# A change to a kernel

A Trainium2 kernel in Tile. Each change is traced through the code before it is run; then its result is given, and at the end why.

## The inputs

The reference program's inputs, by name, type and shape:

~~~text
L0_attn_x: float32 [32, 256, 128]
L0_attn_norm_gamma: float32 [128]
L0_attn_norm_beta: float32 [128]
L0_attn_in_w: float32 [128, 768]
L0_attn_in_b: float32 [768]
L0_attn_conv_w: float32 [256, 1, 3]
L0_attn_conv_b: float32 [256]
L0_attn_A_log: float32 [256, 64]
L0_attn_B_p: float32 [256, 64]
L0_attn_C_p: float32 [256, 64]
L0_attn_D_p: float32 [256]
L0_attn_out_w: float32 [256, 128]
L0_attn_out_b: float32 [128]
L0_ffn_gate_w: float32 [16, 128]
L0_ffn_Wg: float32 [16, 256, 128]
L0_ffn_Wu: float32 [16, 256, 128]
L0_ffn_Wd: float32 [16, 128, 256]
L0_ffn_Ws_g: float32 [256, 128]
L0_ffn_Ws_u: float32 [256, 128]
L0_ffn_Ws_d: float32 [128, 256]
L1_attn_qkv_w: float32 [128, 384]
L1_attn_qkv_b: float32 [384]
L1_attn_gate_w: float32 [128, 128]
L1_attn_gate_b: float32 [128]
L1_attn_ln_g: float32 [128]
L1_attn_ln_b: float32 [128]
L1_ffn_gate_w: float32 [128, 8]
L1_ffn_gate_b: float32 [8]
L1_ffn_w1: float32 [8, 128, 512]
L1_ffn_b1: float32 [8, 512]
L1_ffn_w2: float32 [8, 512, 128]
L1_ffn_b2: float32 [8, 128]
L1_ffn_ws1: float32 [128, 512]
L1_ffn_bs1: float32 [512]
L1_ffn_ws2: float32 [512, 128]
L1_ffn_bs2: float32 [128]
L2_attn_W_dq: float32 [128, 32]
L2_attn_W_uq: float32 [32, 128]
L2_attn_W_dkv: float32 [128, 32]
L2_attn_W_uk: float32 [32, 128]
L2_attn_W_uv: float32 [32, 128]
L2_attn_W_o: float32 [128, 128]
L2_ffn_base_W: float32 [128, 128]
L2_ffn_base_b: float32 [128]
L2_ffn_shared_A: float32 [16, 128]
L2_ffn_shared_B: float32 [128, 16]
L2_ffn_routed_A: float32 [6, 16, 128]
L2_ffn_routed_B: float32 [6, 128, 16]
L2_ffn_router_W: float32 [6, 128]
L2_ffn_router_b: float32 [6]
L3_attn_W_in: float32 [128, 128]
L3_attn_b_in: float32 [128]
L3_attn_W_out: float32 [128, 128]
L3_attn_b_out: float32 [128]
L3_attn_decay: float32 []
L3_attn_mix: float32 []
L3_ffn_in_proj_w: float32 [384, 128]
L3_ffn_in_proj_b: float32 [384]
L3_ffn_out_proj_w: float32 [128, 128]
L3_ffn_out_proj_b: float32 [128]
L3_ffn_ln1_g: float32 [128]
L3_ffn_ln1_b: float32 [128]
L3_ffn_ln2_g: float32 [128]
L3_ffn_ln2_b: float32 [128]
L3_ffn_w_group: float32 [128, 4]
L3_ffn_b_group: float32 [4]
L3_ffn_w_expert: float32 [4, 128, 2]
L3_ffn_b_expert: float32 [4, 2]
L3_ffn_w1: float32 [8, 128, 256]
L3_ffn_b1: float32 [8, 256]
L3_ffn_w2: float32 [8, 256, 128]
L3_ffn_b2: float32 [8, 128]
~~~

## The kernel

This version passes the check below. Parts that the changes do not touch are left out, as marked.

~~~python
import itertools
from contextlib import ExitStack
import numpy as np
import concourse.bass as bass
import concourse.tile as tile
from concourse import mybir
from concourse.masks import make_identity
F32 = mybir.dt.float32
BF16 = mybir.dt.bfloat16
F32R = mybir.dt.float32r
AF = mybir.ActivationFunctionType
ALU = mybir.AluOpType
AX = mybir.AxisListType
PSUM = bass.MemoryType.PSUM
DRAM = bass.MemoryType.DRAM
P = 128
NB, SEQ, D = 32, 256, 128
NT = NB * SEQ // P
# ... lines 19 to 21 left out
class Ctx:
# ... lines 23 to 41 left out
    def pool(self, es, name, bufs=1, space=None):
        kw = {} if space is None else {"space": space}
        return es.enter_context(self.tc.tile_pool(name=name, bufs=bufs, **kw))
# ... lines 45 to 76 left out
        hi, mid, out = (pool.tile(shape, BF16, name=f"{n}_{name}") for n in ("hi", "mid", "rows"))
# ... lines 78 to 85 left out
    def second_biases(self, pool, dst, name):
# ... lines 87 to 91 left out
        rows = self.split(pool, t, self.parts(pool, 3), name)
# ... lines 93 to 125 left out
    def causal(self, pool, name="tri"):
# ... lines 127 to 134 left out
    def beaten(self, pool, v):
# ... lines 136 to 138 left out
        half = n // 2
        for at in (0, half):
# ... lines 141 to 157 left out
    def to_channels(self, dst, pp, wk, stats, affine=None):
# ... lines 159 to 171 left out
class Norm:
# ... lines 173 to 184 left out
    def take(self, src, lo, hi):
        for j in range(lo, hi):
            self.nc.vector.bn_stats(self.st[:, j, :], src[:, j, :])
# ... lines 188 to 190 left out
    def steps(self, lo, hi):
# ... lines 192 to 237 left out
class Slots:
    GROUP, WIDE, NE = 256, D + 2, 8
    ROOM = NT * P + GROUP
    def __init__(self, K, es, tag, ranks):
        self.K, self.tag, self.ranks = K, tag, ranks
# ... lines 243 to 245 left out
        self.rows = dram.tile([self.count, self.WIDE], F32, name=f"{tag}_rows")
        self.back = dram.tile([self.count + ranks * NT * P, D], F32, name=f"{tag}_back")
    def fill(self, pool):
# ... lines 249 to 253 left out
        rows = self.rows.rearrange("(c p n) w -> c p n w", p=P, n=n)
# ... lines 255 to 261 left out
    def begin(self, pool, most):
# ... lines 263 to 281 left out
        self.steps = pool.tile([P, n], F32, name="steps")
# ... lines 283 to 296 left out
    def places(self, pool, bank, picks, out):
# ... lines 298 to 311 left out
        before, total = (
# ... lines 313 to 316 left out
        nc.tensor.matmul(before, self.first, taken, start=True, stop=True)
        nc.tensor.matmul(total, self.every, taken, start=True, stop=True)
# ... lines 319 to 329 left out
        slot = new("slot").rearrange("p (e n) -> p e n", e=NE)
# ... lines 331 to 338 left out
            s = pool.tile([P, most], F32, name="place")[:, 0:n]
# ... lines 340 to 378 left out
        self.K.tc.declare_no_dep(ins, group=key, reason="rows that differ")
# ... lines 380 to 390 left out
    def experts(self, w_all, expert, start, F, act):
        K, tag = self.K, self.tag
        nc = K.nc
        N, FC = self.GROUP // P, F // P
# ... lines 395 to 397 left out
        with ExitStack() as ps:
            gp = K.pool(ps, tag + "g", 4)
            wp = K.pool(ps, tag + "gw", 3)
# ... lines 401 to 404 left out
            def fetch(g):
# ... lines 406 to 419 left out
                place = gp.tile([P, N], mybir.dt.uint32, name="place")
# ... lines 421 to 427 left out
            def rise(g):
                w, xT = state[g][0], state[g][-1]
                h = wp.tile([P, FC, N * P], F32, name="h")
                for c in range(0, FC, 2):
                    hp = ph.tile([P, 2, N * P], F32, name="hp")
# ... lines 433 to 443 left out
            def fall(g):
                w, xs, place, b2, _, h = state.pop(g)
# ... lines 446 to 472 left out
def l0_attn(K):
    nc, ins = K.nc, K.ins
    DI, NS, KW = 256, 64, 384
    GC = 4
    with ExitStack() as es:
# ... lines 478 to 483 left out
        wk = K.pool(es, "a0w", 2)
# ... lines 485 to 496 left out
        R = 12
# ... lines 498 to 559 left out
        def impulse(h):
            kp = pk.tile([P, P // GC, E], F32, name="kp")
            rows = slice(64 * h, 64 * h + 64)
# ... lines 563 to 571 left out
            qs = slice(h * P // GC, (h + 1) * P // GC)
# ... lines 573 to 577 left out
            for i in range(GC):
                dst = bass.AP(
# ... lines 580 to 605 left out
        py = K.pool(es, "a0py", 2, PSUM)
# ... lines 607 to 652 left out
        def respond(c, g):
            yp = py.tile([P, 2, SEQ], F32, name="yp")
            for q in range(2):
                tz = fetched.pop((c, g, q))
                for h in range(2):
                    for i in range(GC):
                        rows = slice(32 * i, 32 * i + 32)
                        to = SEQ if h == 0 else P
# ... lines 661 to 753 left out
def l0_ffn(K):
    nc, ins = K.nc, K.ins
    NE, CAP, F = 16, 32, 256
    ES = NE * CAP
    norm = K.norm_of_x
    with ExitStack() as es:
# ... lines 760 to 798 left out
        for slots in (K.slots1, K.slots3):
# ... lines 800 to 809 left out
        with ExitStack() as ts:
            xp = K.pool(ts, "f0x", 1)
            wk = K.pool(ts, "f0w", 2)
# ... lines 813 to 932 left out
            def take(b, picks):
                xg = px.tile([P, ES], F32, name="xg")
                for h in range(2):
                    nc.tensor.matmul(
                        xg, xn[:, 2 * b + h, :], picks[h], start=h == 0, stop=h == 1
                    )
                nc.scalar.copy(
                    xs[:, :, b].rearrange("p g a s -> p g (a s)"),
                    xg.rearrange("p (g n) -> p g n", g=4),
                )
# ... lines 943 to 978 left out
        with ExitStack() as ps:
# ... lines 980 to 982 left out
            late = None
# ... lines 984 to 990 left out
            for e in range(NE):
                wg, wu, _ = experts[e]
                for hb in range(2):
# ... lines 994 to 1005 left out
                    late = (e, hb, h)
# ... lines 1007 to 1010 left out
        with ExitStack() as ps:
# ... lines 1012 to 1044 left out
            late = []
# ... lines 1046 to 1052 left out
def layer1(K):
    nc, ins = K.nc, K.ins
    NE, F = 8, 512
    FC, CHUNK = F // P, 16
    LONG = 2 * F + FC + D
    S = K.slots1
    before, after = K.norm_of_x, K.next_norm()
# ... lines 1060 to 1066 left out
    with ExitStack() as es:
        sp = K.pool(es, "l1", 1)
        xnT = sp.tile([P, NBLK, 512], F32, name="xnT")
        row = sp.tile([P, NT, S.WIDE], F32, name="row")
# ... lines 1071 to 1076 left out
        wq, wkk, wv, wg = (w[:, i * D : (i + 1) * D] for i in range(4))
# ... lines 1078 to 1106 left out
        active, ready, turned, logits, hold = [], [], [], {}, {}
        def settle(lo):
            hi = lo + CHUNK
            for _ in after.steps(lo, hi):
                yield
            nc.vector.scalar_tensor_tensor(
                nmr[:, lo:hi], after.mean[:, lo:hi], -1.0, after.r[:, lo:hi], ALU.mult, ALU.mult
            )
            yield
            for j in range(lo, hi):
                nc.scalar.activation(
                    row[:, j, 0:D], K.x[:, j, :], AF.Identity, bias=nmr[:, j : j + 1],
                    scale=after.r[:, j : j + 1],
                )
                if j % 4 == 3:
                    ready.append(j // 4)
                yield
# ... lines 1124 to 1155 left out
        def choose(lo):
# ... lines 1157 to 1186 left out
            yield from S.places(rw, lambda: hold.pop(lo), picks, slots)
# ... lines 1188 to 1190 left out
            w0 = row[:, lo:hi, D + 1]
# ... lines 1192 to 1195 left out
            for i in range(2):
                S.belongs(row, lo, n, i)
                if i == 1:
                    nc.gpsimd.tensor_copy(w0, weight[:, lo:hi])
                for j in range(lo, hi):
                    S.send(slots[i][:, j - lo : j - lo + 1], row[:, j, :])
            yield
        def go(g):
            ahead = [a for a in active if a[1] is not None][:1]
            if hold.get(g[1]) is True or (g[1] is not None and g not in ahead):
                return
            word = next(g[0], g)
            if word is g:
                active.remove(g)
            elif word == "PE":
                hold[g[1]] = True
        def beside(pt, pl, n):
            gate(pt, pl)
            for _ in range(n):
                for g in list(active):
                    go(g)
        qs = ExitStack()
        pt = K.pool(qs, "l1pt", 1, PSUM)
        pl = K.pool(qs, "l1pl", 1, PSUM)
        with ExitStack() as at:
            wk = K.pool(at, "l1w", 2)
# ... lines 1222 to 1226 left out
            with ExitStack() as ps:
                pp = K.pool(ps, "l1pp", 2, PSUM)
                pk = K.pool(ps, "l1pk", 2, PSUM)
                K.to_channels(xnT, pp, wk, (before.mean, before.r2), affine=(gamma, beta))
                for blk in range(NBLK):
# ... lines 1232 to 1235 left out
                    sg = wk.tile([P, 512], F32, name="sg")
                    nc.scalar.activation(sg, gp, AF.Sigmoid, bias=bg)
                    nc.vector.scalar_tensor_tensor(kg[:, blk, :], kp, bk, sg, ALU.add, ALU.mult)
# ... lines 1239 to 1243 left out
            def first(blk):
                qp = pq.tile([P, 512], F32, name="qp")
                nc.tensor.matmul(qp, wq, xnT[:, blk, :], start=True, stop=True)
# ... lines 1247 to 1250 left out
                for i in range(4):
                    nc.tensor.matmul(
                        vp[:, i, :], xnT[:, blk, i * P : (i + 1) * P], wv, start=False, stop=i == 3
                    )
                q, k, qr, qm, km = (
                    wk.tile([P, 512], F32, name=n) for n in ("q", "k", "qr", "qm", "km")
                )
                kb, v = kg[:, blk, :], vs[blk % 3]
                nc.scalar.activation(km, kb, AF.Relu, scale=-1.0)
                nc.scalar.activation(k, km, AF.Exp, scale=-1.0)
                nc.scalar.activation(qm, qp, AF.Relu, bias=nbq, scale=-1.0)
                nc.scalar.activation(qr, qp, AF.Relu, bias=bq)
# ... lines 1263 to 1265 left out
                held[blk] = q, k, v, kb
            def second(blk):
                q, k, v, _ = held[blk]
                a_of = []
                for b in range(2):
                    c = b * SEQ
                    t = pa.tile([P, 3, P], F32, name="at")
# ... lines 1273 to 1279 left out
                    a = wk.tile([P, 3, P], F32, name=f"a{b}")
                    nc.vector.tensor_mul(a, t, mask)
                    a_of.append(a)
                held[blk] = a_of, v
            def third(blk):
                a_of, v = held.pop(blk)
                den = wk.tile([P, 4], F32, name="den")
                outs = []
                for b in range(2):
                    o = po.tile([P, 2, D + 1], F32, name="o")
                    for h, tiles in ((0, ((0, 0),)), (1, ((1, 0), (2, 1)))):
                        for n, (i, sh) in enumerate(tiles):
# ... lines 1292 to 1296 left out
                    outs.append(o)
                nc.vector.reciprocal(den, den)
                for i in range(4):
                    j = 4 * blk + i
                    nc.vector.scalar_tensor_tensor(
                        K.x[:, j, :], outs[i // 2][:, i % 2, 0:D], den[:, i : i + 1], K.x[:, j, :],
                        ALU.mult, ALU.add,
                    )
                after.take(K.x, 4 * blk, 4 * blk + 4)
                if (4 * blk + 4) % CHUNK == 0:
                    active.append((settle(4 * blk + 4 - CHUNK), None))
            with K.tc.manual_schedule(
                engines={nc.tensor.engine, nc.scalar.engine, nc.vector.engine}
            ):
                for n in range(NBLK + 2):
# ... lines 1312 to 1315 left out
                    if n < NBLK:
                        first(n)
                        _, k, _, kb = held[n]
                        nc.vector.scalar_tensor_tensor(k, kb, 0.0, k, ALU.max, ALU.add)
                    beside(pt, pl, 10)
# ... lines 1321 to 1323 left out
        with ExitStack() as ps:
            hw = K.pool(ps, "l1h", 2)
            ph = K.pool(ps, "l1ph", 3, PSUM)
            po = K.pool(ps, "l1po2", 2, PSUM)
            h_of = {}
            def rise(blk):
                h = h_of[blk] = hw.tile([P, FC, 512], F32, name="h")
                for c in range(FC):
                    hp = ph.tile([P, 512], F32, name="hp")
                    nc.tensor.matmul(
                        hp, shared[:, c * P : (c + 1) * P], xnT[:, blk, :], start=True, stop=True
                    )
                    b1 = 2 * F + c
                    nc.scalar.activation(h[:, c, :], hp, AF.Gelu, bias=shared[:, b1 : b1 + 1])
            def fall(blk):
                h = h_of.pop(blk)
# ... lines 1340 to 1354 left out
            ):
                for n in range(NBLK + 1):
# ... lines 1357 to 1360 left out
                    beside(pt, pl, 14)
                assert not (active or ready or turned)
                nc.scalar.copy(w_all[0:3, :, 2 * F + FC :], b2[:, 0:NE, :])
                S.finish(rw, LONG, expert, start)
        qs.close()
        S.experts(w_all, expert, start, F, AF.Gelu)
HEADS, HD = 16, 8
PAIRS = HEADS // 2
TURNS = HEADS // 4
ONE = HD
LEAD = 7
# ... lines 1372 to 1378 stand in the diff
    zero, one = K.consts[:, 0:1], K.consts[:, 1:2]
    def slots(v):
        return v.rearrange("p h m (s c) -> p (h m) s c", s=3)[:, :, 0:3:2, :]
    for v in val:
        nc.scalar.copy(
            v.rearrange("p h m c -> p (h m c)"), zero.to_broadcast([P, 2 * PAIRS * 48])
        )
        nc.scalar.copy(
            slots(v)[:, :, :, ONE], one.unsqueeze(2).to_broadcast([P, 2 * PAIRS, 2])
        )
        yield
    keys = [sp.tile([P, PAIRS, SEQ], F32R, name=f"k{i}") for i in range(RING)]
    qs = [sp.tile([P, PAIRS, SEQ], F32R, name=f"q{i}") for i in range(RING)]
    for k, q in zip(keys, qs):
        for t, v in ((k, one), (q, zero)):
            nc.scalar.copy(t, v.unsqueeze(2).to_broadcast([P, PAIRS, SEQ]))
            yield
    nh = 3 if causal else 4
    used = nh * P
    spans = [(0, P), (P, used)] if causal else [(0, SEQ), (SEQ, used)]
    hide = {}
    if causal:
# ... lines 1401 to 1407 left out
        with ExitStack() as ts:
# ... lines 1409 to 1423 left out
            late = tp.tile([2, SEQ], F32, name="late")
            for t, keep, fill in ((below, 1.0, 0.0), (late, 0.0, NEG)):
# ... lines 1426 to 1430 left out
            for k, q in zip(keys, qs):
                for j in range(2):
                    at = H * j + 4 * HD
                    for to, t in ((q, below), (k, late)):
                        nc.sync.dma_start(
                            to[at : at + 2].bitcast(F32),
                            t.unsqueeze(1).to_broadcast([2, PAIRS, SEQ]),
# ... lines 1438 to 1445 left out
            yield
    yield
    xp = K.pool(es, tag + "x", 2)
    hp = K.pool(es, tag + "h", 2)
    wp = K.pool(es, tag + "w", 2)
    ep = K.pool(es, tag + "e", 8)
    dp = K.pool(es, tag + "d", 3, DRAM)
    ps = K.pool(es, tag + "ps", 3, PSUM)
    pt = K.pool(es, tag + "pt", 3, PSUM)
# ... lines 1455 to 1460 stand in the diff
        x = x_of.pop(b)
        for h in range(2):
            nc.tensor.transpose(t[:, h * P : (h + 1) * P], x[:, h, :], K.ident)
        xT_of[b] = xp.tile([P, SEQ], F32, name="xT")
        nc.scalar.copy(xT_of[b], t)
        if bias is not None:
            y = dst[:, 2 * b : 2 * b + 2, :]
            nc.gpsimd.tensor_add(y, y, bias.unsqueeze(1).to_broadcast([P, 2, D]))
    def project(b):
# ... lines 1470 to 1483 stand in the diff
            d = dp.tile([2, 2, P, SEQ], F32, name=f"d{i}")
            for n in range(2):
                nc.sync.dma_start(
                    (d[n] if i == 0 else d[:, n]).rearrange("r p s -> p r s"),
                    half[n].bitcast(F32).unsqueeze(1).to_broadcast([P, 2, SEQ]),
                )
            d = d.rearrange("m n (c j p) s -> j (m n c) p s", j=2, p=PAIRS)
            for j in range(2):
                nc.sync.dma_start(to[64 * j : 64 * j + 4 * HD].bitcast(F32), d[j])
    def contents(b, t):
        xT = xT_of.pop(b)
        for h in range(2):
            nc.tensor.matmul(
                t[:, h, :], xT[:, h * P : (h + 1) * P], wv, start=True, stop=True
            )
        nc.scalar.copy(
            slots(val[b % RING])[:, :, :, 0:HD],
            t.rearrange("p h (m s c) -> p (h m) s c", s=2, c=HD),
        )
    def highs(b, p, j):
        q, k = qs[b % RING], keys[b % RING]
        s = out_of["s"] = ps.tile([P, 512], F32, name="s")
        r = slice(64 * j, 64 * j + TOP)
        for h, (lo, hi) in enumerate(spans):
            nc.tensor.matmul(
                s[:, lo:hi], q[r, p, h * P : (h + 1) * P], k[r, p, 0 : hi - lo],
                start=h == 0, stop=not causal and h == 1,
            )
            yield
        if causal:
            yield from cover(s[:, 0:used], "q", j)
    def maxima(b, p, j):
        if p == 0 and b not in tops:
            tops[b] = wp.tile([P, 3 if causal else 2, 2, PAIRS], F32, name="top")
        nc.vector.tensor_reduce(
            tops[b][:, :, j, p],
            out_of["s"][:, 0:used].rearrange("q (h k) -> q h k", h=3 if causal else 2),
            axis=AX.X, op=ALU.max, negate=True,
        )
    def halve(b):
        top = tops.pop(b)
        if causal:
            nc.vector.tensor_tensor(top[:, 1], top[:, 1], top[:, 2], ALU.min)
        cut = tops[b] = wp.tile([P, 2, 2, HEADS], F32, name="cut")
        high = wp.tile([P, 2, HEADS], F32R, name="high")
        top = top[:, 0:2].rearrange("q h j p -> q h (j p)")
        nc.vector.tensor_copy(high, top)
        nc.vector.tensor_copy(cut[:, :, 0, :], high.bitcast(F32))
        nc.vector.tensor_sub(cut[:, :, 1, :], top, high.bitcast(F32))
    def lower(b, t):
        cut = tops.pop(b)
        t = t[0 : 2 * HEADS].rearrange("n (h q) -> n h q", h=2)
        for h in range(2):
# ... lines 1537 to 1560 stand in the diff
            yield from cover(t, "k", j)
        e = exps[b, p, j] = ep.tile([P, used], F32, name="e")
        nc.scalar.activation(e, t, AF.Exp)
        yield
    def values(b, g):
        m, s = g // 2, g % 2
        if g == 0:
# ... lines 1568 to 1580 stand in the diff
        for i in range(4):
            exps.pop((b, 2 * g + i // 2, i % 2))
        if g == TURNS - 1:
            out_of[b] = xp.tile([P, 2, SEQ], F32, name="out")
            nc.scalar.copy(out_of[b], out_of.pop((b, 0)))
    def heads(b):
        out = out_of.pop(b)
        t = bank().rearrange("p (h m c) -> p h m c", h=2, m=2)
        for h in range(2):
            for m in range(2):
                nc.tensor.transpose(t[:, h, m, :], out[:, m, h * P : (h + 1) * P], K.ident)
        t = t.rearrange("p h m (n c) -> p (h m n) c", c=16)
        rec = wp.tile([P, 2 * HEADS], F32, name="rec")
        on = on_of[b] = wp.tile([P, 2 * HEADS, HD], F32, name="on")
        nc.vector.reciprocal(rec, t[:, :, ONE])
        nc.vector.tensor_mul(on, t[:, :, 0:HD], rec.unsqueeze(2).to_broadcast([P, 2 * HEADS, HD]))
    def back(b):
        on = on_of.pop(b).rearrange("p (h n) c -> p h (n c)", h=2)
        t = bank()[:, 0:SEQ]
        for h in range(2):
            nc.tensor.transpose(t[:, h * P : (h + 1) * P], on[:, h], K.ident)
        oT_of[b] = wp.tile([P, SEQ], F32, name="oT")
        nc.scalar.copy(oT_of[b], t)
    def join(b, t):
        oT = oT_of.pop(b)
        for h in range(2):
# ... lines 1607 to 1614 stand in the diff
        a = t + LEAD
        ahead, known, before = b + RING - 1, (a + 1) // TURNS - 1, b - 1
        fetch, then = FIRST <= ahead < NB, FIRST <= ahead + 1 < NB
        gone = 0 <= before < NB
        for i in range(4):
            p, j = 2 * g + i // 2, i % 2
            both = [weights(b, p, j)] if 0 <= t < total else []
            if a < total:
                high = (a // TURNS, 2 * (a % TURNS) + i // 2, 1 - j)
                both.append(highs(*high))
            for _ in itertools.zip_longest(*both):
# ... lines 1626 to 1631 stand in the diff
            heads(before)
        if g == 2 and gone:
            back(before)
        if 0 <= t - 1 < total:
            values((t - 1) // TURNS, (t - 1) % TURNS)
        if g == 0 and fetch:
            project(ahead)
        if (a + 1) % TURNS == 0 and 0 <= known < NB:
            halve(known)
        if g == 0 and then:
            x_of[ahead + 1] = rows(ahead + 1)
        if g == 1:
            known = a // TURNS - 1
            if then or 0 <= known < NB:
                m = bank()
                if 0 <= known < NB:
                    lower(known, m[:, SEQ:])
                if then:
                    turn(ahead + 1, m[:, 0:SEQ])
        if g == 3 and (gone or fetch):
            m = bank().rearrange("p (n h d) -> p n h d", n=2, h=2)
            if gone:
                join(before, m[:, 0])
# ... lines 1655 to 1660 stand in the diff
            x_of[b] = rows(b)
# ... lines 1662 to 1671 stand in the diff
    DC = 32
    with ExitStack() as es:
        sp = K.pool(es, "a2", 1)
        xw = K.pool(es, "a2x", 2)
        wo = K.load(sp, "a2_wo")
        w = sp.tile([P, 3, P], F32, name="wqkv")
        with ExitStack() as ps:
            wp = K.pool(ps, "a2w", 1)
            pp = K.pool(ps, "a2p", 1, PSUM)
            up = K.load(wp, "a2_up")
            down = K.load(wp, "a2_down", ins["a2_down"].rearrange("n r d -> r n d"), [DC, 2, D])
# ... lines 1683 to 1689 left out
        norm, after = K.norms
        rp = K.pool(es, "a2r", 3)
        closing = []
        ready = [0]
        def enter():
            for lo in range(0, NT, 8):
# ... lines 1696 to 1699 left out
                for j in range(lo, lo + 8, 2):
                    norm.take(K.x, j, j + 2)
                    yield
                for _ in norm.steps(lo, lo + 8):
# ... lines 1704 to 1706 left out
        def rows(b):
            while ready[0] < 2 * b + 2:
# ... lines 1709 to 1711 left out
                j = 2 * b + i
                nc.gpsimd.tensor_scalar(
                    xn[:, i, :], K.x[:, j, :], norm.mean[:, j : j + 1], norm.r[:, j : j + 1],
                    ALU.subtract, ALU.mult,
                )
            return xn
        def beside(count=2):
            for _ in range(2):
                next(entering, None)
# ... lines 1721 to 1737 stand in the diff
    nc, ins = K.nc, K.ins
    NE, R, CHUNK = 6, 16, 16
    NR = R * (NE + 1)
    norm, mid = K.norms[1], K.norms[0]
    with ExitStack() as es:
        sp = K.pool(es, "m", 1)
        wk = K.pool(es, "mw", 2)
        lw = K.pool(es, "ml", 2)
        base = K.load(sp, "f2_base")
# ... lines 1747 to 1760 left out
        nc.vector.tensor_scalar(rest, dm[:, 1:2], -1.0, 1.0, ALU.mult, ALU.add)
# ... lines 1762 to 1778 left out
        gates = [sp.tile([P, CHUNK, NE], F32, name=f"gate{i}") for i in range(2)]
        bank = {
            n: K.pool(es, "m" + n, 1, PSUM)
            for n in ("turn", "route", "low", "turnh", "up", "turnx", "in", "out")
# ... lines 1783 to 1788 left out
        def scale(blk):
            xn = xn_of[blk] = wk.tile([P, 4, D], F32, name="xn")
            for i in range(4):
                j = 4 * blk + i
                nc.scalar.activation(
                    xn[:, i, :], K.x[:, j, :], AF.Identity, bias=nmr[:, j : j + 1],
                    scale=norm.r[:, j : j + 1],
                )
        def turn(blk):
            t = psum("turn", 512)
            K.transpose4(t, xn_of.pop(blk))
            nc.scalar.copy(xT(blk), t)
        def route(blk):
# ... lines 1802 to 1806 left out
            lo, at = 4 * blk // CHUNK * CHUNK, 4 * blk % CHUNK
            if at == 0:
                logits[lo] = lw.tile([P, CHUNK, NE], F32, name="lg")
# ... lines 1810 to 1812 left out
            if at == CHUNK - 4:
                work.append(choose(lo))
        def choose(lo):
            n = CHUNK
            g = gates[lo // CHUNK % 2]
            lg = logits.pop(lo)
# ... lines 1819 to 1828 left out
            nc.vector.tensor_reduce(m, lg, axis=AX.X, op=ALU.add)
# ... lines 1830 to 1835 left out
            for i in range(2):
# ... lines 1837 to 1847 left out
                if i == 0:
                    nc.vector.scalar_tensor_tensor(rest, pick, -2.0, g, ALU.mult, ALU.add)
                    yield
                    v = rest
                picks.append(pick)
# ... lines 1853 to 1856 left out
            nc.vector.tensor_reduce(m, g, axis=AX.X, op=ALU.add)
# ... lines 1858 to 1864 left out
        def low(blk):
            hp = psum("low", 4, NR)
            for i in range(4):
                nc.tensor.matmul(
                    hp[:, i, :], xT(blk)[:, i * P : (i + 1) * P], down, start=True, stop=True
                )
            h = hs[blk % 2]
            nc.scalar.copy(h[:, :, 0:R], hp[:, :, 0:R])
            at = 4 * blk % CHUNK
            g = gates[4 * blk // CHUNK % 2][:, at : at + 4, :]
            nc.vector.tensor_mul(
                h[:, :, R:NR].rearrange("p i (e r) -> p i e r", r=R),
                hp[:, :, R:NR].rearrange("p i (e r) -> p i e r", r=R),
                g.unsqueeze(3).to_broadcast([P, 4, NE, R]),
            )
        def turn_low(blk):
# ... lines 1881 to 1883 left out
            hT = hT_of[blk] = wk.tile([NR + 1, 512], F32, name="hT")
            nc.scalar.copy(hT, t)
        def rise(blk):
            o = psum("up", 4, D)
            hT = hT_of.pop(blk)
# ... lines 1889 to 1894 left out
            mid.take(K.x, 4 * blk, 4 * blk + 4)
            if (4 * blk + 4) % CHUNK == 0:
                work.append(mid.steps(4 * blk + 4 - CHUNK, 4 * blk + 4))
        def scale_x(blk):
            xn = xo_of[blk] = wk.tile([P, 4, D], F32, name="xo")
# ... lines 1900 to 1905 left out
        def turn_x(blk):
            t = psum("turnx", 512)
            K.transpose4(t, xo_of.pop(blk))
# ... lines 1909 to 1911 left out
        def enter(blk):
            t, hp = xs[blk % 2], psum("in", 512)
            nc.tensor.matmul(hp, w_now, t[:, :, 1 : SEQ + 1], start=True, stop=False)
            nc.tensor.matmul(hp, w_old, t[:, :, 0:SEQ], start=False, stop=True)
            h = st_of[blk] = wk.tile([P, 2, SEQ], F32, name="hx")
            nc.scalar.activation(h.rearrange("p b s -> p (b s)"), hp, AF.Relu, bias=b_in)
        def states(blk):
            h = st_of[blk]
            st = st_of[blk] = wk.tile([P, 2, SEQ], F32, name="st")
# ... lines 1921 to 1940 left out
        with K.tc.manual_schedule(engines={nc.tensor.engine, nc.scalar.engine, nc.vector.engine}):
# ... lines 1942 to 1949 left out
def l3_ffn(K):
    nc, ins = K.nc, K.ins
    NG, NE, F = 4, 8, 256
    FC, CHUNK = F // P, 8
    S = K.slots3
    LONG = 2 * F + FC + D
    with ExitStack() as es:
        sp = K.pool(es, "f3", 1)
        row = sp.tile([P, NT, S.WIDE], F32, name="y")
# ... lines 1959 to 1962 left out
        S.begin(sp, CHUNK)
        ln = K.load_bcast(sp, "f3_ln", 4 * D).rearrange("p (n d) -> p n d", n=4)
        after, first = K.norms
        nmr = sp.tile([P, NT], F32, name="nmr")
        def spread(n, i):
            return ln[:, i : i + 1, :].to_broadcast([P, n, D])
        with ExitStack() as ps:
            wp = K.pool(ps, "f3w", 1)
            qkv = K.load(wp, "f3_qkv")
            wq, wk, wv = qkv[:, 0:P], qkv[:, P : 2 * P], qkv[:, 2 * P :]
            wo = K.load(wp, "f3_wo")
            cols = K.load(wp, "f3_cols")
            bo = K.load(wp, "f3_bo")
            gate_w = K.load(wp, "f3_gate_w")
            gate_b = K.load_bcast(wp, "f3_gate_b", NG + NE)
            qb, kb, bv = cols[:, 0:1], cols[:, 1:2], cols[:, 2:3]
            nc.vector.tensor_scalar_mul(wq, wq, HD**-0.5)
            nc.vector.tensor_scalar_mul(qb, qb, HD**-0.5)
            bias = wp.tile([P, D], F32, name="bias")
            with ExitStack() as bs:
# ... lines 1983 to 1986 left out
                nc.tensor.matmul(t, bvs, wo, start=True, stop=False)
                nc.tensor.matmul(t, K.ones, bo, start=False, stop=True)
                nc.vector.tensor_copy(bias, t)
            with ExitStack() as bs:
                K.second_biases(K.pool(bs, "f3b2", 1), b2, "f3_b2")
            order = wp.tile([P, NG], F32, name="order")
# ... lines 1993 to 1997 left out
            def enter():
                for lo in range(0, NT, CHUNK):
                    for j in range(lo, lo + CHUNK, 2):
                        first.take(K.x, j, j + 2)
                        yield
                    for _ in first.steps(lo, lo + CHUNK):
                        yield
                    nc.vector.scalar_tensor_tensor(
                        nmr[:, lo : lo + CHUNK], first.mean[:, lo : lo + CHUNK], -1.0,
                        first.r[:, lo : lo + CHUNK], ALU.mult, ALU.mult,
                    )
                    yield
                    ready[0] = lo + CHUNK
            entering = enter()
            def rows(b):
                while ready[0] < 2 * b + 2:
                    next(entering, None)
                for j in (2 * b, 2 * b + 1):
                    nc.scalar.activation(
                        y[:, j, :], K.x[:, j, :], AF.Identity, bias=nmr[:, j : j + 1],
# ... lines 2018 to 2020 left out
            active, pairs, turned, logits, hold = [], [], [], {}, {}
            def settle(lo):
                hi = lo + CHUNK
                e = nc.vector if hi == NT else nc.gpsimd
                for _ in after.steps(lo, hi):
                    yield
                for j in range(lo, hi, 2):
                    two = y[:, j : j + 2, :]
                    for i in range(2):
                        e.tensor_scalar(
                            two[:, i, :], two[:, i, :], after.mean[:, j + i : j + i + 1],
                            after.r[:, j + i : j + i + 1], ALU.subtract, ALU.mult,
                        )
                    e.tensor_mul(two, two, spread(2, 0))
                    e.tensor_add(two, two, spread(2, 1))
                    pairs.append(j)
                    yield
            def gate(bank):
                count = [g for g in active if hold.get(g[1])][:1]
# ... lines 2040 to 2042 left out
                new = pairs.pop(0) if pairs else None
                old = turned.pop() if turned else None
                out = t[:, SEQ : SEQ + 2 * (NG + NE)].rearrange("p (n e) -> p n e", n=2)
                if new is not None:
# ... lines 2047 to 2054 left out
                if new is not None:
                    yT = lw.tile([P, SEQ], F32, name="yT")
                    nc.scalar.copy(yT, t[:, 0:SEQ])
                    turned.append((new, yT))
                if old:
                    lo, at = old[0] // CHUNK * CHUNK, old[0] % CHUNK
                    if at == 0:
                        logits[lo] = lw.tile([P, CHUNK, NG + NE], F32, name="lge")
# ... lines 2063 to 2066 left out
                    if at == CHUNK - 2:
                        active.append((choose(lo), lo))
# ... lines 2069 to 2071 left out
            def choose(lo):
                n, hi = CHUNK, lo + CHUNK
                lge = logits.pop(lo)
# ... lines 2075 to 2084 left out
                nc.vector.tensor_reduce(sum_g, e, axis=AX.X, op=ALU.add)
# ... lines 2086 to 2106 left out
                two = new("two", 2)
                nc.vector.tensor_reduce(two, both, axis=AX.X, op=ALU.add)
                yield
                high, low = new("high"), new("low")
                nc.vector.tensor_tensor(high, two[:, :, 0], two[:, :, 1], ALU.max)
                nc.vector.tensor_tensor(low, two[:, :, 0], two[:, :, 1], ALU.min)
                yield
                nc.vector.tensor_sub(low, low, high)
                nc.scalar.activation(low, low, AF.Exp)
                later = new("later")
                nc.vector.tensor_tensor(later, two[:, :, 1], two[:, :, 0], ALU.is_gt)
# ... lines 2118 to 2122 left out
                nc.vector.scalar_tensor_tensor(low, low, 1.0, sum_g, ALU.add, ALU.mult)
                yield
                nc.vector.tensor_sub(pick[:, :, :, 0], best, pick[:, :, :, 1])
                nc.vector.reciprocal(row[:, lo:hi, D + 1], low)
                yield
                slot = lw.tile([P, n], mybir.dt.uint32, name="slot")
                yield from S.places(
                    rw, lambda: hold.pop(lo), [pick.rearrange("p n g e -> p n (g e)")], [slot]
                )
                for j in range(lo, hi):
                    S.send(slot[:, j - lo : j - lo + 1], row[:, j, :])
                    yield
            def go(g):
                before = [a for a in active if a[1] is not None][:1]
                if hold.get(g[1]) is True or (g[1] is not None and g not in before):
                    return
                word = next(g[0], g)
                if word is g:
                    active.remove(g)
                elif word == "PE":
                    hold[g[1]] = True
            def beside():
                for _ in range(2):
# ... lines 2146 to 2151 stand in the diff
                        gate(bank)
# ... lines 2153 to 2169 stand in the diff
            S.belongs(row, 0, NT, 0)
            lw = K.pool(ps, "f3lw", 2)
            rw = K.pool(ps, "f3rw", 1)
            for _ in run:
                pass
        with ExitStack() as ps:
            w_all = K.pool(ps, "f3wa", 1).tile([P, NE, LONG], F32, name="w_all")
            for e in range(NE):
                nc.sync.dma_start(w_all[:, e, 0:F], ins["f3_w1"][e])
# ... lines 2179 to 2186 left out
            S.finish(K.pool(ps, "f3n", 1), LONG, expert, start)
            S.experts(w_all, expert, start, F, AF.Relu)
        dst = K.out.rearrange("(j p) d -> p j d", p=P)
        with ExitStack() as ps:
            ps.enter_context(K.tc.manual_schedule(engines={nc.scalar.engine, nc.vector.engine}))
            bp = K.pool(ps, "f3b", 4)
            last = first
            def join(i):
                t = S.results(bp, 0, i)
                nc.vector.tensor_add(y[:, i : i + 8, :], y[:, i : i + 8, :], t)
                last.take(y, i, i + 8)
            def close(lo, hi):
# ... lines 2199 to 2202 left out
                for j in range(lo, hi):
                    nc.scalar.activation(
                        y[:, j, :], y[:, j, :], AF.Identity, bias=nmr[:, j : j + 1],
                        scale=last.r[:, j : j + 1],
                    )
            def end(i):
                s = slice(i, i + 4)
                nc.vector.tensor_mul(y[:, s, :], y[:, s, :], spread(4, 2))
                nc.gpsimd.tensor_add(K.x[:, s, :], K.x[:, s, :], y[:, s, :])
                nc.sync.dma_start(dst[:, s, :], K.x[:, s, :])
# ... lines 2213 to 2220 left out
def build(tc, ins, out):
    with ExitStack() as es:
        K = Ctx(tc, ins, es)
        K.out = out
        K.slots1 = Slots(K, es, "f1", 2)
        K.slots3 = Slots(K, es, "f3", 1)
# ... lines 2227 to 2232 left out
def layout(i):
# ... lines 2234 to 2237 left out
    def row(v):
        return np.asarray(v).reshape(1, -1)
    L = {"x": np.asarray(i["L0_attn_x"]).reshape(NB * SEQ, D)}
    a = {k[8:]: np.asarray(v) for k, v in i.items() if k.startswith("L0_attn_")}
    L["a0_in_w"] = a["in_w"]
    L["a0_in_bu"] = row(a["in_b"][:256])
# ... lines 2244 to 2246 left out
    L["a0_conv_b"] = row(a["conv_b"])
    for n, v in (("A", a["A_log"]), ("B", a["B_p"]), ("C", a["C_p"])):
        L["a0_" + n] = v.reshape(2, P, -1).transpose(0, 2, 1).reshape(P, P)
    L["a0_out_w"], L["a0_out_b"] = a["out_w"], row(a["out_b"])
# ... lines 2251 to 2258 left out
    L["a1_bv"] = row(a["qkv_b"][256:])
    a = {k[7:]: np.asarray(v) for k, v in i.items() if k.startswith("L1_ffn_")}
    L["f1_gate_w"], L["f1_gate_b"] = a["gate_w"], row(a["gate_b"])
# ... lines 2262 to 2264 left out
    L["f1_b2"] = np.concatenate([a["b2"], row(a["bs2"])])
    def paired(w):
        w = np.asarray(w)
        w = w.reshape(w.shape[0], 2, 2, 2, 2, HD).transpose(0, 5, 3, 1, 4, 2)
        return w.reshape(w.shape[0], HEADS * HD)
# ... lines 2270 to 2276 left out
    L["f2_up"] = np.concatenate(
        [a["shared_B"].T, a["routed_B"].transpose(0, 2, 1).reshape(-1, D), row(a["base_b"])]
    )
    L["f2_router_w"], L["f2_router_b"] = a["router_W"].T, row(a["router_b"])
    a = {k[8:]: np.asarray(v) for k, v in i.items() if k.startswith("L3_attn_")}
    L["a3_w_in"], L["a3_w_out"] = a["W_in"].T, a["W_out"].T
    L["a3_b_in"], L["a3_b_out"] = col(a["b_in"]), row(a["b_out"])
    L["a3_dm"] = row(np.stack([a["decay"], a["mix"]]))
    a = {k[7:]: np.asarray(v) for k, v in i.items() if k.startswith("L3_ffn_")}
    w, b = a["in_proj_w"].T, row(a["in_proj_b"])
# ... lines 2287 to 2290 left out
    L["f3_wo"], L["f3_bo"] = a["out_proj_w"].T, row(a["out_proj_b"])
    L["f3_ln"] = row(np.stack([a["ln1_g"], a["ln1_b"], a["ln2_g"], a["ln2_b"]]))
# ... lines 2293 to 2295 left out
    L["f3_gate_b"] = row(np.concatenate([a["b_group"], a["b_expert"].reshape(-1)]))
# ... lines 2297 to 2299 left out
def kernel(**inputs):
# ... lines 2301 to 2308 left out
    out = nc.dram_tensor("out_0", (NB * SEQ, D), F32, kind="ExternalOutput").ap()
# ... lines 2310 to 2312 left out
    return r.results[0]["out_0"].reshape(NB, SEQ, D)
~~~

## The check

Each version is built for the chip and then run in the instruction-level simulator with its race detector on. The run must end, and the outputs must be finite and agree with the reference within bounds. A version can fail by a data race, a semaphore race, a deadlock, NaN or inf, wrong values, a read of memory that it has not written, or a refusal by the build. The simulator fills memory that was never written with NaN and refuses most reads of bytes that still belong to an earlier tile. Tile gives a tile its slot at its first write; tiles of one tag take their slots in the order in which the code first writes them, while other ready work may be reordered; a deadlock over slots is found when the kernel is built. The race detector takes semaphore waits and drains, with what follows from them, as order. Queue order serves between TensorE's matmuls and transposes, except in the row-tile case below; on another engine it does not order a compute instruction's write after an earlier compute instruction's read, whatever the distance. It also counts as data races, when nothing orders them, two engines on one PSUM bank and 32-partition quadrant, reads included; two matmuls from different row tiles of one tiling mode into one bank and quadrant; and two Pool instructions in which different Q7 cores both read or both write the same 16 partitions, the cores being counted from each operand's start partition. A wait on an engine's compute instruction covers its earlier compute instructions. Most reads of SBUF or PSUM bytes last written under another tensor's name are refused, padding included.

## Change 1, to the kernel above

~~~diff
--- before.py
+++ after.py
@@ -1372,7 +1372,7 @@
 FIRST = 2
 RING = 4
 TOP = 48
-def attention(K, es, tag, rows, wq, wk, wv, qb, kb, wo, bias, dst, causal, beside, more):
+def attention(K, es, tag, rows, wq, wk, wv, qb, kb, wo, bias, dst, causal, beside, done, more):
     nc = K.nc
     sp = K.pool(es, tag + "s", 1)
     val = [sp.tile([P, 2, PAIRS, 48], F32, name=f"val{i}") for i in range(RING)]
@@ -1455,6 +1455,10 @@
     pa = K.pool(es, tag + "pa", 1, PSUM)
     pm = K.pool(es, tag + "pm", 1, PSUM)
     x_of, xT_of, tops, exps, out_of, on_of, oT_of = {}, {}, {}, {}, {}, {}, {}
+    late = []
+    def settle():
+        while late:
+            late.pop(0)()
     def bank():
         return pm.tile([P, 512], F32, name="m")
     def turn(b, t):
@@ -1470,14 +1474,21 @@
         t = bank().rearrange("p (i s) -> p i s", i=2)
         for i, w in enumerate((wq, wk)):
             nc.tensor.matmul(t[:, i, :], w, xT_of[b], start=True, stop=True)
-        for i, (bias, to) in enumerate(((qb, qs[b % RING]), (kb, keys[b % RING]))):
-            half = [hp.tile([P, SEQ], F32R, name=f"half{n}") for n in range(2)]
-            hi, lo = half
+        his = []
+        for i, bias in enumerate((qb, kb)):
+            hi = hp.tile([P, SEQ], F32R, name=f"high{i}")
+            his.append(hi)
             if bias is None:
                 nc.scalar.copy(hi, t[:, i, :])
+            else:
+                nc.scalar.activation(hi, t[:, i, :], AF.Identity, bias=bias)
+        late.append(lambda: lows(b, t, his))
+    def lows(b, t, his):
+        for i, (bias, to) in enumerate(((qb, qs[b % RING]), (kb, keys[b % RING]))):
+            hi, lo = half = his[i], hp.tile([P, SEQ], F32R, name=f"low{i}")
+            if bias is None:
                 nc.vector.tensor_sub(lo, t[:, i, :], hi.bitcast(F32))
             else:
-                nc.scalar.activation(hi, t[:, i, :], AF.Identity, bias=bias)
                 nc.vector.scalar_tensor_tensor(
                     lo, t[:, i, :], bias, hi.bitcast(F32), ALU.add, ALU.subtract
                 )
@@ -1537,24 +1548,26 @@
             nc.tensor.transpose(
                 t[:, h, :], cut[:, h].rearrange("q i n -> q (i n)"), K.ident
             )
-        row = wp.tile([2 * HEADS, SEQ], F32R, name="row")
-        nc.vector.tensor_copy(row, t.rearrange("n h q -> n (h q)"))
-        for i in range(2):
-            for j in range(2):
-                r = i * HEADS + j * PAIRS
-                at = 64 * j + TOP + i
-                nc.sync.dma_start(
-                    qs[b % RING][at : at + 1].bitcast(F32), row[r : r + PAIRS].bitcast(F32)
-                )
+        def place():
+            row = wp.tile([2 * HEADS, SEQ], F32R, name="row")
+            nc.vector.tensor_copy(row, t.rearrange("n h q -> n (h q)"))
+            for i in range(2):
+                for j in range(2):
+                    r = i * HEADS + j * PAIRS
+                    at = 64 * j + TOP + i
+                    nc.sync.dma_start(
+                        qs[b % RING][at : at + 1].bitcast(F32), row[r : r + PAIRS].bitcast(F32)
+                    )
+        late.append(place)
     def weights(b, p, j):
         q, k = qs[b % RING], keys[b % RING]
         r = slice(64 * j, 64 * j + 64)
         t = pt.tile([P, used], F32, name="t")
         for kh in range(2):
-            late = kh * P if causal else 0
+            skip = kh * P if causal else 0
             nc.tensor.matmul(
-                t[:, kh * SEQ : kh * SEQ + SEQ - late], k[r, p, kh * P : (kh + 1) * P],
-                q[r, p, late:SEQ], start=kh == 0, stop=not causal and kh == 1,
+                t[:, kh * SEQ : kh * SEQ + SEQ - skip], k[r, p, kh * P : (kh + 1) * P],
+                q[r, p, skip:SEQ], start=kh == 0, stop=not causal and kh == 1,
             )
             yield
         if causal:
@@ -1568,13 +1581,13 @@
             out_of[b, 0] = pa.tile([P, 2, SEQ], F32, name="o")
         o = out_of[b, 0][:, m]
         for kh in range(2):
-            late = kh * P if causal else 0
+            skip = kh * P if causal else 0
             for i in range(4):
                 e = exps[b, 2 * g + i // 2, i % 2]
                 nc.tensor.matmul(
-                    o[32 * i : 32 * i + 32, late:SEQ],
+                    o[32 * i : 32 * i + 32, skip:SEQ],
                     val[b % RING][:, kh, 4 * m + i, 16 * s : 16 * s + 32],
-                    e[:, kh * SEQ : kh * SEQ + SEQ - late],
+                    e[:, kh * SEQ : kh * SEQ + SEQ - skip],
                     start=kh == 0 and s == 0, stop=kh == 1 and s == 1,
                     tile_position=(0, 32 * i),
                 )
@@ -1607,8 +1620,11 @@
             nc.tensor.matmul(
                 t[:, h, :], oT[:, h * P : (h + 1) * P], wo, start=True, stop=True
             )
-        y = dst[:, 2 * b : 2 * b + 2, :]
-        nc.vector.tensor_add(y, y, t)
+        def add():
+            y = dst[:, 2 * b : 2 * b + 2, :]
+            nc.vector.tensor_add(y, y, t)
+            done(b)
+        late.append(add)
     total = NB * TURNS
     def step(t):
         b, g = t // TURNS, t % TURNS
@@ -1626,6 +1642,8 @@
                 pass
             if a < total:
                 maxima(*high)
+            if i == 0:
+                settle()
             if i == 1:
                 beside()
         if g == 1 and gone:
@@ -1655,6 +1673,8 @@
             if fetch:
                 contents(ahead, m[:, 1])
         beside()
+        if t >= total:
+            settle()
         more(t, bank)
     with K.tc.manual_schedule(engines={nc.tensor.engine, nc.scalar.engine, nc.vector.engine}):
         for b in range(FIRST):
@@ -1662,10 +1682,12 @@
         for b in range(FIRST):
             turn(b, bank()[:, 0:SEQ])
             project(b)
+            settle()
             contents(b, bank()[:, 0:SEQ].rearrange("p (h d) -> p h d", h=2))
         x_of[FIRST] = rows(FIRST)
         for t in range(-LEAD, total + TURNS):
             step(t)
+        settle()
         more(None, bank)
 def l2_attn(K):
     nc, ins = K.nc, K.ins
@@ -1721,17 +1743,16 @@
             for _ in range(count):
                 if closing and next(closing[0], after) is after:
                     closing.pop(0)
+        def done(b):
+            after.take(K.x, 2 * b, 2 * b + 2)
+            if b % 4 == 3:
+                closing.append(after.steps(2 * b - 6, 2 * b + 2))
         def more(t, bank):
             if t is None:
                 beside(100)
-            elif t % TURNS == TURNS - 1 and 0 <= t // TURNS - 1 < NB:
-                b = t // TURNS - 1
-                after.take(K.x, 2 * b, 2 * b + 2)
-                if b % 4 == 3:
-                    closing.append(after.steps(2 * b - 6, 2 * b + 2))
         for _ in attention(
             K, es, "a2", rows, w[:, 0, :], w[:, 1, :], w[:, 2, :], None, None, wo, None, K.x, True,
-            beside, more,
+            beside, done, more,
         ):
             pass
 def middle(K, scratch, fills):
@@ -2146,6 +2167,12 @@
                     next(entering, None)
                 for g in list(active):
                     go(g)
+            def done(b):
+                after.take(y, 2 * b, 2 * b + 2)
+                two = K.x[:, 2 * b : 2 * b + 2, :]
+                nc.gpsimd.tensor_add(two, two, spread(2, 3))
+                if (2 * b + 2) % CHUNK == 0:
+                    active.append((settle(2 * b + 2 - CHUNK), None))
             def more(t, bank):
                 if t is None:
                     while active or pairs or turned:
@@ -2153,17 +2180,11 @@
                         for g in list(active):
                             go(g)
                     return
-                b, p = t // TURNS - 1, t % TURNS
-                if p == TURNS - 1 and 0 <= b < NB:
-                    after.take(y, 2 * b, 2 * b + 2)
-                    two = K.x[:, 2 * b : 2 * b + 2, :]
-                    nc.gpsimd.tensor_add(two, two, spread(2, 3))
-                    if (2 * b + 2) % CHUNK == 0:
-                        active.append((settle(2 * b + 2 - CHUNK), None))
-                if p == 2 or t >= NB * TURNS:
+                if t % TURNS == 2 or t >= NB * TURNS:
                     gate(bank)
             run = attention(
-                K, ps, "f3", rows, wq, wk, wv, qb, kb, wo, bias, y, False, beside, more
+                K, ps, "f3", rows, wq, wk, wv, qb, kb, wo, bias, y, False, beside,
+                done, more,
             )
             next(run)
             yield row.rearrange("p n w -> p (n w)"), itertools.islice(run, 3 * RING)
~~~

### Trace

Step 1. The hunks in order.
- Signature: `done` is inserted before `more`.
- `late = []` and `settle()` are added beside the dictionaries.
- `project`: tags `half0`/`half1` become `high0`, `high1`, `low0`, `low1` in pool `hp` (2 slots). The subtraction and the DMAs move into `lows`, queued in `late`. It reads PSUM tile `t` from `bank()` (tag `m`, one slot).
- `lower`: the copy into `row` and the four DMAs into `qs` move into `place`, queued.
- `weights`, `values`: local `late` becomes `skip`.
- `join`: the vector add moves into `add`, which then calls `done(b)`.
- `step`: `settle()` after `maxima` at `i == 0`, and after `beside()` when `t >= total`.
- Prologue and end: a `settle()` each.
- `l2_attn`, `l3_ffn`: statistics move from `more` to `done`.

Step 2. Names. Do the closures hold the right objects? `lambda: lows(b, t, his)` is made in a call of `project`, so b, t and his belong to that call. In `lower`, `t` is rebound to the 32-partition view before `place` runs, and is not rebound again. `add` holds `t` and `b` of its own `join`. The earlier `late = tp.tile([2, SEQ], ...)` shares the function's variable, but it is used in the causal setup before the pools open; `late = []` comes later. The inner functions that assigned `late` now use `skip`. `hi, lo = half = his[i], hp.tile(...)` gives both names and a pair, so `half[n]` works. Both call sites pass `beside, done, more` in the new order. No name goes astray in the printed lines.

Step 3. The single slot of `pm`. Can a later `bank()` be written before a deferred reader of the earlier one appears in the code? That could wait for ever, since the release needs all accessors and TensorE, ScalarE and VectorE are manually scheduled. The uses per step, by g:
- g=0: `project`; leaves `lows`.
- g=1: settle at `i == 0` runs `lows`; then `heads`, then `m = bank()` for `lower` and `turn`; leaves `place`.
- g=2: settle runs `place`; then `back`; then `gate(bank)` in layer 3.
- g=3: nothing queued; then `bank()` for `join` and `contents`; leaves `add`.
- next g=0: settle runs `add`; then `project`.

In each step the queueing bank is the last one written before the next settle. `more` takes a bank only at `t % TURNS == 2` or `t >= NB * TURNS`. At g=2 nothing is queued after `back`, and for the tail `if t >= total: settle()` stands ahead of `more`. The printed bodies of `beside` call no `bank()`. Slot order holds.

Step 4. First trips. The prologue does `turn(0)`, `project(0)`, `settle()`, `contents(0)`, so the bank of `project` has all its readers before `contents` opens the next. The same holds for b=1. At t=-7: g=1, b=-2, ahead=1, `then` is true, so m is used by `turn(2)`; `known` is -1, so nothing is queued. At t=-4: g=0, b=-1, ahead=2, `project(2)` runs; a=3, so `halve(0)` follows. At t=-3, `i == 0` runs `lows(2)`; then a=4, known=0, `lower(0)` and `turn(3)` share m. At t=-2 `place` writes rows 48, 49, 112 and 113 of `qs[0]`. `weights(0)` first reads at t=0. No reader precedes its writer.

Step 5. Middle trip, b=10. At t=40, `project(13)` writes hi; at t=41, `lows(13)` sends to `qs[1]` and `keys[1]`. The previous tenant of ring place 1 is batch 9, whose last `weights` were at t=39. `highs(13)` begins where a=52, so t=45. `lower(11)` is at t=41, `place` at t=42, `weights(11)` from t=44. While `place` writes, `highs` reads rows below `TOP`. `contents(13)` at t=43 needs `xT_of[13]`, which `project` did not pop. Order in the code is right everywhere, and Tile derives the waits from it.

Step 6. Last trips, total=128. At t=127, before=30: `join(30)` queues `add`. At t=128, `i == 0` settles it; no `project`, as ahead=35. At t=131, before=31: `join(31)` queues, and `settle()` follows `beside()`, ahead of `gate`. The final `settle()` finds nothing; `more(None, bank)` then drains. Every batch gets one `done`.

Step 7. PSUM contents across the longer gap. At g=1 `turn` now writes `m[:, 0:SEQ]` before VectorE reads `m[:, SEQ:]`; at g=3 `contents` writes `m[:, 1]` with `start=True` before `add` reads `m[:, 0]`. Does the later start destroy the first half? The Trainium skill's PSUM page says the starting matmul clears status bits over the bank, not data, and unwritten bytes stay readable. None of these groups accumulates after its start, so cleared bits cost nothing. Two engines on one bank: `scalar.copy(xT)` and the later vector copy access one tile, and Tile serializes same-bank pairs of two engines within a tensor.

Step 8. The `hp` slots. `high0` is written at t=40 and next at t=44, with two slots; readers finish at t=41 in code order. `low0` likewise. The high tile is fully written before the subtraction, and both tiles before the DMA. The operands of `tensor_sub` and `scalar_tensor_tensor` are unchanged: one PSUM input, one SBUF input. SBUF grows from 4 to 8 tiles of 1 KiB per partition, 4 KiB more. The total cannot be formed, since many allocations are left out; the remaining doubt is there.

Step 9. `done` in layer 2: `after.take` follows the add on `K.x`, which is the last write to these columns, bias having been added in `turn`. `closing.append(after.steps(2*b-6, 2*b+2))` comes at b=3, 7, ..., 31, when all eight columns have been taken. After b=31, `beside(100)` remains.

Step 10. `done` in layer 3: at 2b+2 divisible by 8, `settle(2*b + 2 - CHUNK)` goes on `active`, after its four batches. The inner `settle` of `attention` is another scope, so it is not shadowed. It now enters `active` one partial step later, at g=0, before `beside`, in the same ascending order. The GpSimd add on `K.x` comes after `rows` of that batch. `gate` keeps its steps; parts of its body are left out and the diff does not alter them.

Step 11. Weighing. No fault is found. The riskiest access is the deferred vector read of the one-slot bank after the producing step; it closes by `if i == 0:` / `settle()` ahead of every next `bank()`, and by `if t >= total:` / `settle()` in the tail. The residual risks are 4 KiB of SBUF and the unseen parts of `gate` and `places`. The forecast is that it passes.

Verdict before the run: it passes the check (chance of passing: 89 in 100).

### Result

The version passed the check. It also gave the right result on a Trainium2 chip.

## Why change 1 passed

A near version deadlocked:

~~~text
DeadlockException: Deadlock detected!
Tile m_34208 (needed by I-34209, InstMatmult from kernel.py::2070) is waiting for a slot of tag 'm' (without tag= or offset=, a tile's tag is its name) of pool 'f3pm' (bufs=1); all of that tag's slots are held by m_34201.
If the tiles on a line above must be live at the same time, raise bufs= for their tag or give some of them another tag.
  line 2329, in kernel: with tile.TileContext(nc) as tc:
~~~

From that version to this one:

~~~diff
--- before.py
+++ after.py
@@ -1674,4 +1674,6 @@
                 contents(ahead, m[:, 1])
         beside()
+        if t >= total:
+            settle()
         more(t, bank)
     with K.tc.manual_schedule(engines={nc.tensor.engine, nc.scalar.engine, nc.vector.engine}):
~~~

The weakest place is the tail of layer 3's attention. `join` opens the one-slot tag `m` and leaves its reader, `add`, in `late`. A later `bank()` written before that reader appears would wait for a slot whose release depends on it, with the three compute engines in manual order. In ordinary steps the settle at `i == 0` comes before the next bank. The last step, t=131, has no such successor: g is 3, `join(31)` queues `add`, and since `t >= NB * TURNS`, `more` calls `gate(bank)` in the same step. The lines `if t >= total:` / `settle()` run `add(31)` first.

The near version lacks exactly those two lines and was refused: a tile of tag `m` in pool `f3pm` (bufs=1), needed by an `InstMatmult`, waits while `m_34201` holds the slot. The message does not name the functions, but by the line numbers of the diff its line 2070 falls in the left-out lines of `gate`. The two missing lines act only from t=128 on, where the bank of `join(31)` is the only one whose reader is still queued when `more` is called. At t=128 the settle at `i == 0` already handles `add(30)`. Layer 2's `more` takes no bank.

The rule, from the message and the code: with the engines in manual order, a one-slot tile's last reader must be written before any instruction of its own engine that depends on the next tile of its tag. The former code wrote `nc.vector.tensor_add(y, y, t)` inside `join`, ahead of `more`. This version was also right on the chip.

The trace in hindsight. The forecast was right. Steps 3 and 6 decided it: the settle before `more` at t=131, the place where the near version deadlocked.

False: step 3, "`more` takes a bank only at `t % TURNS == 2` or `t >= NB * TURNS`"; with `t is None` it also calls `gate(bank)`, after the final `settle()`. Step 9, "bias having been added in `turn`"; layer 2 passes `None` for bias, so `turn` adds nothing. Step 10, "one partial step later, at g=0, before `beside`"; for b=31 it is t=131, g=3, after `beside()`.

The pass settles the doubt over 4 KiB of SBUF. The unseen parts of `gate` and `places` were left open; the build found no deadlock in them.

To carry over. When the last reader of a one-slot PSUM tile is deferred to a queue, check that the queue is emptied before every later tile of that tag, above all in the final steps, where a callback may open a bank in the same step.
